# A change to a kernel

A Trainium2 kernel in Tile for eight cores. Each change is traced through the code before it is run; then its result is given, and at the end why.

## The inputs

From the reference program:

~~~python
kernel_name = 'mk_xattn_seq_d1_seqx_r8_172d52'
~~~

The reference program's inputs, by name, type and shape, before any split over the cores:

~~~text
x: bfloat16 [8, 100, 128]
ctx_1024: bfloat16 [8, 1444, 128]
L0_xattn_W_qs: bfloat16 [128, 1024]
L0_xattn_W_ks: bfloat16 [128, 1024]
L0_xattn_W_vs: bfloat16 [128, 1024]
L0_xattn_fc_w: bfloat16 [1024, 128]
L0_xattn_fc_b: bfloat16 [128]
L0_xattn_ln_g: bfloat16 [128]
L0_xattn_ln_b: bfloat16 [128]
~~~

## The kernel

This version passes the check below.

~~~python
import concourse.bass as bass
import concourse.tile as tile
from concourse import mybir
from concourse.masks import make_identity
BF = mybir.dt.bfloat16
F32 = mybir.dt.float32
AF = mybir.ActivationFunctionType
ALU = mybir.AluOpType
PSUM = bass.MemoryType.PSUM
ET = mybir.EngineType
NQ, LK, D, H = 100, 1444, 128, 16
NB, REM = 11, 36
MAIN = NB * 128
LIM = 40.0
def input_shard_spec():
    b = ("core_a", "core_b", "hbm")
    return {"x": (b, None, None), "ctx_1024": (b, None, None)}
def kernel(tc, ins, outs):
    nc = tc.nc
    out = outs[0]
    x, ctx = ins["x"], ins["ctx_1024"]
    wq, wk, wv, fc = (ins["L0_xattn_" + n] for n in ("W_qs", "W_ks", "W_vs", "fc_w"))
    fcb, lng, lnb = (ins["L0_xattn_" + n] for n in ("fc_b", "ln_g", "ln_b"))
    PE, ACT, DVE, POOL = nc.tensor, nc.scalar, nc.vector, nc.gpsimd
    with (
        tc.tile_pool(name="sb", bufs=1) as sb,
        tc.tile_pool(name="pp", bufs=4) as pp,
        tc.tile_pool(name="wk", bufs=2) as wkp,
        tc.tile_pool(name="psS", bufs=4, space=PSUM) as psS,
        tc.tile_pool(name="psO", bufs=2, space=PSUM) as psO,
        tc.tile_pool(name="psM", bufs=2, space=PSUM) as psM,
    ):
        x_sb = sb.tile([NQ, D], BF, name="x_sb")
        wk_sb = [sb.tile([128, n], BF, name=f"wk_sb{n}") for n in (256, 768)]
        wq_sb = [sb.tile([128, n], BF, name=f"wq_sb{n}") for n in (256, 768)]
        wv_sb = sb.tile([128, 1024], BF, name="wv_sb")
        fc_sb = sb.tile([128, 8, D], BF, name="fc_sb")
        c_sb = [sb.tile([128, n, D], BF, name=f"c_sb{n}") for n in (4, NB - 4)]
        ca_sb = sb.tile([128, D], BF, name="ca_sb")
        cb_sb = sb.tile([128, D], BF, name="cb_sb")
        fcb_sb = sb.tile([128, D], BF, name="fcb_sb")
        wvz = sb.tile([128, 8, 2, 128], BF, name="wvz")
        half = [sb.tile([128, 128], BF, name=f"half{i}") for i in range(2)]
        g_sb = sb.tile([NQ, D], BF, name="g_sb")
        b_sb = sb.tile([NQ, D], BF, name="b_sb")
        ident = sb.tile([128, 128], BF, name="ident")
        ones = sb.tile([128, 128], BF, name="ones")
        warm = sb.tile([128, 512], BF, name="warm")
        eps = sb.tile([NQ, 1], F32, name="eps")
        bd0 = [sb.tile([128, 2, NQ], BF, name=f"bd0{pr}") for pr in range(2)]
        bd = [None] + [sb.tile([128, 2, 2, NQ], BF, name=f"bd{q}") for q in range(1, 4)]
        cmain = ctx[0, 0:MAIN, :].rearrange("(p j) d -> p j d", j=NB)
        nc.sync.dma_start(out=x_sb[:], in_=x[0, :, :])
        nc.sync.dma_start(out=wq_sb[0][:], in_=wq[:, 0:256])
        nc.sync.dma_start(out=wk_sb[0][:], in_=wk[:, 0:256])
        nc.sync.dma_start(out=c_sb[0][:], in_=cmain[:, 0:4, :])
        nc.sync.dma_start(out=c_sb[1][:], in_=cmain[:, 4:NB, :])
        nc.sync.dma_start(out=wk_sb[1][:], in_=wk[:, 256:1024])
        nc.sync.dma_start(out=wq_sb[1][:], in_=wq[:, 256:1024])
        nc.sync.dma_start(out=wv_sb[:], in_=wv[:, :])
        nc.sync.dma_start(out=fc_sb[:], in_=fc.rearrange("(p k) d -> k p d", k=128))
        with tc.manual_schedule(engines={ET.Pool, ET.DVE}):
            make_identity(nc, ident[:])
            DVE.memset(warm[:], 0.0)
            DVE.memset(ca_sb[:], 0.0)
            DVE.memset(cb_sb[:], 0.0)
            for pr in range(2):
                DVE.memset(bd0[pr][:], 0.0)
            DVE.memset(fcb_sb[:], 0.0)
            DVE.memset(eps[:], 1e-5)
            DVE.memset(ones[:], 1.0)
            for i in range(2):
                DVE.memset(half[i][:], 0.0)
                DVE.memset(half[i][:, 64 * i:64 * i + 64], 1.0)
            for q in range(1, 4):
                DVE.memset(bd[q][:], 0.0)
            ACT.preload_act_table_set("natural_log_exp_and_others")
            POOL.dma_start(out=ca_sb[0:REM, :], in_=ctx[0, MAIN:LK, :])
            POOL.dma_start(out=cb_sb[64:64 + REM, :], in_=ctx[0, MAIN:LK, :])
            POOL.dma_start(out=fcb_sb[0:1, :], in_=fcb.rearrange("(o d) -> o d", o=1))
            POOL.dma_start(out=g_sb[:], in_=lng[:].partition_broadcast(NQ))
            POOL.dma_start(out=b_sb[:], in_=lnb[:].partition_broadcast(NQ))
            for i in range(2):
                POOL.memset(wvz[:, :, i, 64 * (1 - i):64 * (1 - i) + 64], 0.0)
            wvp = wv_sb[:].rearrange("p (a i c) -> p a i c", a=8, i=2)
            for i in range(2):
                POOL.tensor_copy(wvz[:, :, i, 64 * i:64 * i + 64], wvp[:, :, i, :])
        xT = sb.tile([128, NQ], BF, name="xT")
        wkT0 = [sb.tile([128, 128], BF, name=f"wkT0{pr}") for pr in range(2)]
        wkT = [None] + [sb.tile([128, 2, 128], BF, name=f"wkT{q}") for q in range(1, 4)]
        qT = [sb.tile([128, 400], BF, name=f"qT{q}") for q in range(4)]
        ctxT = [sb.tile([128, n, 128], BF, name=f"ctxT{i}") for i, n in enumerate((4, 4, 5))]
        vo = [sb.tile([128, 2, NQ], BF, name=f"vo{q}") for q in range(4)]
        def blk(j):
            return c_sb[0][:, j, :] if j < 4 else c_sb[1][:, j - 4, :] if j < NB else (ca_sb, cb_sb)[j - NB][:]
        def blkT(j):
            g = min(j // 4, 2)
            return ctxT[g][:, j - 4 * g, :]
        def wcol(w, q, pr):
            c0 = (2 * q + pr) * 128 - (256 if q else 0)
            return w[min(q, 1)][:, c0:c0 + 128]
        def tr_ctx(g, copy, pool, tag, half=None):
            n = 5 if g == 2 else 4
            ks = range(n) if half is None else range(2 * half, 2 * half + 2)
            t = pool.tile([128, len(ks), 128], BF, name="ct_ps", tag=tag)
            for m, k in enumerate(ks):
                PE.transpose(t[:, m, :], blk(4 * g + k), ident[:])
            copy(ctxT[g][:, ks[0]:ks[0] + len(ks), :], t[:])
        def tr_wk(q, copy, pool, tag):
            t = pool.tile([128, 2, 128], BF, name="wkT_ps", tag=tag)
            for pr in range(2):
                PE.transpose(t[:, pr, :], wcol(wk_sb, q, pr), ident[:])
            copy(wkT[q][:], t[:])
        def proj_q(q, copies, pool, tag):
            u = pool.tile([128, 2, NQ], F32, name="qh_ps", tag=tag)
            for pr in range(2):
                PE.matmul(u[:, pr, :], lhsT=wcol(wq_sb, q, pr), rhs=xT[:], start=True, stop=True)
            for i in range(2):
                r = slice(64 * i, 64 * i + 64)
                copies[i](bd[q][r, :, i, :], u[r, :, :])
        def proj_k(q, copies, pool, tag):
            e = pool.tile([128, 2, 200], F32, name="qp_ps", tag=tag)
            for pr in range(2):
                PE.matmul(e[:, pr, :], lhsT=wkT[q][:, pr, :], rhs=bd[q][:, pr, :, :], start=True, stop=True)
            n = 400 // len(copies)
            ef = e[:].rearrange("p a b -> p (a b)")
            for i, cp in enumerate(copies):
                cp(qT[q][:, i * n:(i + 1) * n], ef[:, i * n:(i + 1) * n])
        blocks = [(q, j) for q in range(4) for j in range(NB + 1 - q % 2)]
        N = len(blocks)
        st, P = {}, {}
        def scores(g):
            if g >= N:
                return
            q, j = blocks[g]
            s = st[g] = psS.tile([128, 512], F32, name="s_ps", tag="s")
            PE.matmul(s[:, 0:400], lhsT=blkT(j), rhs=qT[q][:], start=True, stop=j < NB)
            if j == NB:
                PE.matmul(s[:, 0:400], lhsT=blkT(NB + 1), rhs=qT[q + 1][:], start=False, stop=True)
        def expo(g):
            q, j = blocks[g]
            p, k = (q, j // 2), j % 2
            if k == 0:
                if j == NB - 1 and q % 2 == 0:
                    P[p] = rem[q] = rem[q + 1] = sb.tile([128, 2, 400], BF, name=f"Prem{q}")
                else:
                    P[p] = pp.tile([128, 2, 400], BF, name="P", tag="P", bufs=10)
            ACT.activation(P[p][:, k, :], st[g][:, 0:400], AF.Exp, scale=0.125)
        O, rem, acc = {}, {}, {}
        def pv(g):
            q, j = blocks[g]
            if j == 0:
                O[q] = psO.tile([128, 512], F32, name="o_ps", tag="o")
            mm = [(j, P[q, j // 2][:, j % 2, :])]
            if j == 0 and q % 2 == 1:
                mm = [(NB + 1, rem[q][:, 1, :])] + mm
            last = g + 1 == N or blocks[g + 1][0] != q
            for n, (b, p) in enumerate(mm):
                PE.matmul(O[q][:, 0:400], lhsT=blk(b), rhs=p, start=j == 0 and n == 0, stop=last and n == len(mm) - 1)
        def adds(q, k):
            add = lambda o, x, y: DVE.tensor_tensor(o, x, y, op=ALU.add)
            r = slice(64, 64 + REM) if q % 2 else slice(0, REM)
            if q == 3:
                if k == 1:
                    a = acc[q, "a"] = wkp.tile([128, 2, 400], BF, name="acca")
                    add(a[:], P[q, k - 1][:], P[q, k][:])
                    add(a[r, 0, :], a[r, 0, :], rem[q][r, 1, :])
                if 2 <= k <= 4:
                    a = acc[q, "a"]
                    add(a[:], a[:], P[q, k][:])
                if k == 4:
                    f = acc[q] = wkp.tile([128, 400], BF, name="accf")
                    add(f[:], a[:, 0, :], a[:, 1, :])
                return
            if k == 1:
                acc[q, "b"] = wkp.tile([128, 2, 400], BF, name="accb")
                POOL.tensor_tensor(acc[q, "b"][:], P[q, k - 1][:], P[q, k][:], op=ALU.add)
            if k == 3:
                acc[q, "a"] = wkp.tile([128, 2, 400], BF, name="acca")
                add(acc[q, "a"][:], P[q, k - 1][:], P[q, k][:])
                add(acc[q, "a"][:], acc[q, "a"][:], acc[q, "b"][:])
            if k == 4:
                a = acc[q, "a"]
                f = acc[q] = wkp.tile([128, 400], BF, name="accf")
                add(a[:], a[:], P[q, k][:])
                add(f[:], a[:, 0, :], a[:, 1, :])
                if q % 2 == 1:
                    add(f[r, :], f[r, :], rem[q][r, 1, :])
            if k == 5:
                f = acc[q]
                add(f[:], f[:], P[q, k][:, 0, :])
                if q % 2 == 0:
                    add(f[r, :], f[r, :], rem[q][r, 1, :])
        ob = {}
        def evac(q, copies):
            ob[q] = wkp.tile([128, 400], BF, name="ob")
            n = 400 // len(copies)
            for i, cp in enumerate(copies):
                cp(ob[q][:, i * n:(i + 1) * n], O[q][:, i * n:(i + 1) * n])
        fin = {}
        def finish_pe(q, between=lambda: None):
            l = psM.tile([128, 2, NQ], F32, name="l_ps", tag="m")
            v = psM.tile([128, 2, NQ], F32, name="v_ps", tag="m")
            fin[q] = l, v
            denom = [acc[q][:]] + ([P[3, 5][:, 0, :]] if q == 3 else [])
            mm = [(i, f.rearrange("p (a i n) -> p a i n", a=2, i=2)[:, :, i, :]) for f in denom for i in range(2)]
            for n, (i, f) in enumerate(mm):
                PE.matmul(l[:], lhsT=half[i][:], rhs=f, start=n == 0, stop=n == len(mm) - 1)
            between()
            for pr in range(2):
                for i in range(2):
                    c = 2 * pr + i
                    PE.matmul(v[:, pr, :], lhsT=wvz[:, 2 * q + pr, i, :], rhs=ob[q][:, c * NQ:(c + 1) * NQ], start=i == 0, stop=i == 1)
        rng = sb.tile([128, 4], F32, name="rng")
        okb = sb.tile([128, 4], BF, name="okb")
        okc = sb.tile([1, 1], mybir.dt.int32, name="okc")
        def finish_ln(q):
            l, v = fin[q]
            ri = wkp.tile([128, 2, NQ], F32, name="ri")
            ln = wkp.tile([128, 2, NQ], F32, name="ln")
            ACT.activation(ln[:], l[:], AF.Ln)
            ACT.activation(ri[:], ln[:], AF.Exp, scale=-1.0)
            DVE.tensor_tensor(vo[q][:], v[:], ri[:], op=ALU.mult)
            DVE.tensor_reduce(rng[:, q:q + 1], ln[:], axis=mybir.AxisListType.XY, op=ALU.max, apply_absolute_value=True)
        V, A = DVE.tensor_copy, ACT.copy
        with tc.manual_schedule(engines={ET.PE, ET.Activation, ET.DVE}):
            wps = psO.tile([128, 512], F32, name="w_ps", tag="o")
            def fill(n, cols=64):
                for _ in range(n):
                    PE.matmul(wps[:, 0:cols], lhsT=warm[:, 0:128], rhs=warm[:, 0:cols], start=True, stop=True)
            fill(3, 512)
            fill(6)
            t = psS.tile([128, NQ], BF, name="xT_ps", tag="s")
            PE.transpose(t[:], x_sb[:], ident[0:NQ, 0:NQ])
            V(xT[:], t[:])
            fill(8)
            half_of = list(enumerate((V, A)))
            for pr, cp in half_of:
                u = (psS, psM)[pr].tile([128, NQ], F32, name="u_ps", tag="sm"[pr])
                PE.matmul(u[:], lhsT=wcol(wq_sb, 0, pr), rhs=xT[:], start=True, stop=True)
                for i in range(2):
                    r = slice(64 * i, 64 * i + 64)
                    cp(bd0[pr][r, i, :], u[r, :])
            fill(2)
            for pr, cp in half_of:
                t = (psM, psO)[pr].tile([128, 128], BF, name="wkT0_ps", tag="mo"[pr])
                PE.transpose(t[:], wcol(wk_sb, 0, pr), ident[:])
                cp(wkT0[pr][:], t[:])
            fill(5)
            tr_ctx(0, A, psS, "s", 0)
            for pr, cp in half_of:
                e = (psS, psM)[pr].tile([128, 200], F32, name="e_ps", tag="sm"[pr])
                PE.matmul(e[:], lhsT=wkT0[pr][:], rhs=bd0[pr][:], start=True, stop=True)
                cp(qT[0][:, 200 * pr:200 * pr + 200], e[:])
            tr_ctx(0, V, psM, "m", 1)
            fill(4)
            scores(0)
            scores(1)
            tr_ctx(1, V, psM, "m")
            scores(2)
            tr_ctx(2, V, psM, "m")
            def ypairs(p0, p1):
                for p in range(p0, p1):
                    PE.matmul(y[:], lhsT=vo[p // 2][:, p % 2, :], rhs=fc_sb[:, p, :], start=False, stop=p == 7)
            for g in range(N):
                q, j = blocks[g]
                last = g + 1 == N or blocks[g + 1][0] != q
                k = j // 2
                expo(g)
                scores(g + 3)
                pv(g)
                if last and q < 3:
                    evac(q, (V,))
                if j % 2 == 0 and not last:
                    continue
                adds(q, k)
                if q == 0:
                    if k == 0:
                        tr_wk(1, V, psM, "m")
                        proj_q(1, (V, V), psM, "m")
                    if k == 1: proj_k(1, (V,), psM, "m")
                    if k == 3: tr_wk(2, V, psM, "m")
                    if k == 4: proj_q(2, (V, V), psM, "m")
                if q == 1:
                    if k == 0: proj_k(2, (V,), psM, "m")
                    if k == 1: tr_wk(3, V, psM, "m")
                    if k == 2: finish_pe(0)
                    if k == 3: proj_q(3, (V, V), psM, "m")
                    if k == 4:
                        finish_ln(0)
                        proj_k(3, (V,), psM, "m")
                if q > 1:
                    if k == 1: finish_pe(q - 1)
                    if k == 2 and q == 2: finish_ln(1)
            finish_ln(2)
            evac(3, (V,))
            y = psS.tile([NQ, D], F32, name="y_ps", tag="s")
            def early():
                PE.matmul(y[:], lhsT=xT[:], rhs=ident[:], start=True, stop=False)
                PE.matmul(y[:], lhsT=ones[:, 0:NQ], rhs=fcb_sb[:], start=False, stop=False)
                ypairs(0, 4)
            finish_pe(3, early)
            ypairs(4, 6)
            finish_ln(3)
            ypairs(6, 8)
            bs = sb.tile([NQ, 6], F32, name="bs")
            mv = sb.tile([NQ, 2], F32, name="mv")
            DVE.bn_stats(bs[:], y[:])
            DVE.tensor_scalar(okb[:], rng[:], LIM, None, op0=ALU.is_le)
            okp = psM.tile([1, 4], F32, name="ok_ps", tag="m")
            PE.matmul(okp[:], lhsT=ones[:, 0:1], rhs=okb[:], start=True, stop=True)
            DVE.bn_aggr(mv[:], bs[:])
            rs = sb.tile([NQ, 1], F32, name="rs")
            ACT.activation(rs[:], mv[:, 1:2], AF.Ln, bias=eps[:])
            ACT.activation(rs[:], rs[:], AF.Exp, scale=-0.5)
            yt = sb.tile([NQ, D], F32, name="yt")
            DVE.scalar_tensor_tensor(yt[:], y[:], mv[:, 0:1], g_sb[:], op0=ALU.subtract, op1=ALU.mult)
            DVE.tensor_reduce(okc[:], okp[:], axis=mybir.AxisListType.X, op=ALU.min)
            mine = sb.tile([NQ, D], BF, name="mine")
            DVE.scalar_tensor_tensor(mine[:], yt[:], rs[:], b_sb[:], op0=ALU.mult, op1=ALU.add)
        flag = nc.values_load(okc[:], engines=(ET.PE, ET.Activation, ET.Pool))
        with tc.If(flag < 128):
            POOL.memset(mine[:], 0.0)
        every = sb.tile([NQ // 2, 8, 2 * D], BF, name="every")
        with tc.collective(replica_groups=[list(range(8))], shared_outs=[every[:]], sems=1) as cc:
            (recv,) = cc.sems
            cc.remote_dma_broadcast_einops(every[:], mine[:], remote_sem=recv, repeat="R (p k) f -> S p R (k f)", sizes=dict(k=2))
            cc.wait_inc(recv, 16, acquire=[every[:]])
        nc.sync.dma_start(out=out.rearrange("r (p k) d -> p r (k d)", k=2), in_=every[:])
~~~

## The check

Each version is built for the chip and then run in the instruction-level simulator with its race detector on. The run must end, and the outputs must be finite and agree with the reference within bounds. A version can fail by a data race, a semaphore race, a deadlock, NaN or inf, wrong values, a read of memory that it has not written, or a refusal by the build. The simulator fills memory that was never written with NaN and refuses most reads of bytes that still belong to an earlier tile. Tile gives a tile its slot at its first write; tiles of one tag take their slots in the order in which the code first writes them, while other ready work may be reordered; a deadlock over slots is found when the kernel is built.

## Change 1, to the kernel above

~~~diff
--- before.py
+++ after.py
@@ -26,6 +26,7 @@
         tc.tile_pool(name="sb", bufs=1) as sb,
         tc.tile_pool(name="pp", bufs=4) as pp,
         tc.tile_pool(name="wk", bufs=2) as wkp,
+        tc.tile_pool(name="lnp", bufs=4) as lnp,
         tc.tile_pool(name="psS", bufs=4, space=PSUM) as psS,
         tc.tile_pool(name="psO", bufs=2, space=PSUM) as psO,
         tc.tile_pool(name="psM", bufs=2, space=PSUM) as psM,
@@ -168,9 +169,6 @@
                 if 2 <= k <= 4:
                     a = acc[q, "a"]
                     add(a[:], a[:], P[q, k][:])
-                if k == 4:
-                    f = acc[q] = wkp.tile([128, 400], BF, name="accf")
-                    add(f[:], a[:, 0, :], a[:, 1, :])
                 return
             if k == 1:
                 acc[q, "b"] = wkp.tile([128, 2, 400], BF, name="accb")
@@ -202,7 +200,7 @@
             l = psM.tile([128, 2, NQ], F32, name="l_ps", tag="m")
             v = psM.tile([128, 2, NQ], F32, name="v_ps", tag="m")
             fin[q] = l, v
-            denom = [acc[q][:]] + ([P[3, 5][:, 0, :]] if q == 3 else [])
+            denom = [acc[q][:]] if q < 3 else [P[3, 5][:, 0, :], acc[3, "a"][:, 0, :], acc[3, "a"][:, 1, :]]
             mm = [(i, f.rearrange("p (a i n) -> p a i n", a=2, i=2)[:, :, i, :]) for f in denom for i in range(2)]
             for n, (i, f) in enumerate(mm):
                 PE.matmul(l[:], lhsT=half[i][:], rhs=f, start=n == 0, stop=n == len(mm) - 1)
@@ -211,17 +209,24 @@
                 for i in range(2):
                     c = 2 * pr + i
                     PE.matmul(v[:, pr, :], lhsT=wvz[:, 2 * q + pr, i, :], rhs=ob[q][:, c * NQ:(c + 1) * NQ], start=i == 0, stop=i == 1)
-        rng = sb.tile([128, 4], F32, name="rng")
-        okb = sb.tile([128, 4], BF, name="okb")
+        rng = sb.tile([128, 2], F32, name="rng")
+        okb = sb.tile([128, 2], BF, name="okb")
         okc = sb.tile([1, 1], mybir.dt.int32, name="okc")
         def finish_ln(q):
             l, v = fin[q]
             ri = wkp.tile([128, 2, NQ], F32, name="ri")
-            ln = wkp.tile([128, 2, NQ], F32, name="ln")
+            ln = lnp.tile([128, 2, NQ], F32, name="ln")
             ACT.activation(ln[:], l[:], AF.Ln)
             ACT.activation(ri[:], ln[:], AF.Exp, scale=-1.0)
             DVE.tensor_tensor(vo[q][:], v[:], ri[:], op=ALU.mult)
-            DVE.tensor_reduce(rng[:, q:q + 1], ln[:], axis=mybir.AxisListType.XY, op=ALU.max, apply_absolute_value=True)
+            if q == 0:
+                fin["ln"] = ln
+            elif q < 3:
+                m = lnp.tile([128, 2, NQ], F32, name="lnm")
+                POOL.tensor_tensor(m[:], fin["ln"][:], ln[:], op=ALU.abs_max)
+                fin["ln"] = m
+            if q > 1:
+                DVE.tensor_reduce(rng[:, q - 2:q - 1], (fin["ln"] if q == 2 else ln)[:], axis=mybir.AxisListType.XY, op=ALU.max, apply_absolute_value=True)
         V, A = DVE.tensor_copy, ACT.copy
         with tc.manual_schedule(engines={ET.PE, ET.Activation, ET.DVE}):
             wps = psO.tile([128, 512], F32, name="w_ps", tag="o")
@@ -278,22 +283,22 @@
                     if k == 0:
                         tr_wk(1, V, psM, "m")
                         proj_q(1, (V, V), psM, "m")
-                    if k == 1: proj_k(1, (V,), psM, "m")
+                    if k == 2: proj_k(1, (A,), psM, "m")
                     if k == 3: tr_wk(2, V, psM, "m")
                     if k == 4: proj_q(2, (V, V), psM, "m")
                 if q == 1:
-                    if k == 0: proj_k(2, (V,), psM, "m")
+                    if k == 0: proj_k(2, (A,), psM, "m")
                     if k == 1: tr_wk(3, V, psM, "m")
                     if k == 2: finish_pe(0)
-                    if k == 3: proj_q(3, (V, V), psM, "m")
-                    if k == 4:
+                    if k == 3:
                         finish_ln(0)
-                        proj_k(3, (V,), psM, "m")
+                        proj_q(3, (V, V), psM, "m")
+                    if k == 5: proj_k(3, (A,), psM, "m")
                 if q > 1:
-                    if k == 1: finish_pe(q - 1)
-                    if k == 2 and q == 2: finish_ln(1)
+                    if k == 2: finish_pe(q - 1)
+                    if k == 3 and q == 2: finish_ln(1)
+            evac(3, (V,))
             finish_ln(2)
-            evac(3, (V,))
             y = psS.tile([NQ, D], F32, name="y_ps", tag="s")
             def early():
                 PE.matmul(y[:], lhsT=xT[:], rhs=ident[:], start=True, stop=False)
@@ -307,7 +312,7 @@
             mv = sb.tile([NQ, 2], F32, name="mv")
             DVE.bn_stats(bs[:], y[:])
             DVE.tensor_scalar(okb[:], rng[:], LIM, None, op0=ALU.is_le)
-            okp = psM.tile([1, 4], F32, name="ok_ps", tag="m")
+            okp = psM.tile([1, 2], F32, name="ok_ps", tag="m")
             PE.matmul(okp[:], lhsT=ones[:, 0:1], rhs=okb[:], start=True, stop=True)
             DVE.bn_aggr(mv[:], bs[:])
             rs = sb.tile([NQ, 1], F32, name="rs")
~~~

### Trace

1. The hunks in order.
 - New SBUF pool `lnp`, bufs=4.
 - `adds` for q=3: the `accf` tile is dropped.
 - `finish_pe`: for q=3 `denom` becomes `P[3,5][:,0,:]` and both halves of `acc[3,"a"]`.
 - `rng` and `okb` shrink to [128, 2]. `ln` moves to `lnp`, and a POOL `abs_max` into `lnm` is added. `tensor_reduce` runs only for q=2 and q=3, into column q-2.
 - Loop: `proj_k(1)` moves from k=1 to k=2, with its copy on ACT. `proj_k(2)` copies on ACT. `finish_ln(0)` moves to k=3, ahead of `proj_q(3)`. `proj_k(3)` moves to k=5 on ACT. `finish_pe(q-1)` moves to k=2 and `finish_ln(1)` to k=3. `evac(3)` goes before `finish_ln(2)`.
 - `okp` becomes [1, 2].

2. Block numbering. Even q has 12 blocks (j 0..11), odd q has 11 (j 0..10), so N=46, with starts at g=0, 12, 23, 35. The tail of the body runs when j is odd or the block is last: k=0..5 for every q, with k=5 at j=11 (even q) or j=10 (odd q). So `if k == 5: proj_k(3, ...)` does run, at g=22.

3. Is `qT[1]` written before its first read? The first reader is `scores(11)`, whose second matmul uses `qT[q + 1]`; it is issued at g=8. `proj_k(1)` is issued at g=5, so the write comes first. `qT[2]`: `proj_k(2)` at g=13, first reader `scores(23)` at g=20. `qT[3]`: `proj_k(3)` at g=22, first reader `scores(34)` at g=31. Their inputs: `bd[1]` and `wkT[1]` at g=1; `wkT[2]` at g=7 and `bd[2]` at g=9; `wkT[3]` at g=15 and `bd[3]` at g=19. All precede.

4. Can the ACT copy be stuck in the ordered ACT queue? At g=5 the order is `expo(5)`, then PE `scores(8)`, `pv(5)`, the two `e` matmuls, then the ACT copy, then `expo(6)`. The `e` matmuls need earlier DVE copies and a psM slot. `scores(8)` needs the psS slot of an s tile already consumed by an earlier `expo`. Nothing there depends on `expo(6)`. The copy reads F32 PSUM and writes BF SBUF, which the Trainium skill's PSUM page allows ScalarE. The same order holds at g=13 and g=22.

5. psM slots (bufs=2, tag "m") through q=1: `e2` at g=13, `t3` at g=15, `l0` and `v0` at g=17, `u3` at g=19, `e3` at g=22. `l0` follows the release of `e2` or an earlier tile, by an ACT copy already queued. At g=19 the ACT queue has `expo(19)`, `Ln(l0)`, `Exp`; DVE has `adds(1,3)`, the `vo[0]` multiply, then the two copies of `u3`. `u3` needs the slot of `l0`, freed by `Ln`, which needs only PE work issued earlier. `e3` needs `v0`'s slot, freed by the multiply, which sits in DVE before `u3`'s copies. No cycle arises.

6. psM in q=2 and q=3: `l1`, `v1` at g=28 (j=5), read at g=30 by `finish_ln(1)`. `l2`, `v2` at g=40, read by `finish_ln(2)` after the loop. No "m" tile is asked for between. Then `l3` and `v3` take the slots freed by `Ln(l2)` and the `vo[2]` multiply; both are queued ahead of anything waiting on `finish_pe(3)`. `evac(3)` on DVE now precedes that multiply, but it waits only for `pv(45)`, issued in the loop. `okp` comes after `finish_ln(3)`, which reads both `l3` and `v3`.

7. Does a later `finish_pe` read a recycled `ob` or `accf`? `ob` has 2 slots: `ob[2]` replaces `ob[0]` (read at g=17), and `ob[3]` replaces `ob[1]` (read at g=28), with evacs at g=34 and after the loop. `accf`: `acc[2]` first written at q=2 k=4 (g=32), replacing `acc[0]`. `acc[1]` is read at g=28 and not replaced, as the q=3 tile is gone. Every old reader is issued earlier.

8. Denominator for q=3. `acc[3,"a"]` is P[3,0]+P[3,1] plus `rem` rows 64..99 in half 0, then P[3,2], P[3,3], P[3,4]. That covers j=0..9 and the remainder. `P[3,5][:,0,:]` is j=10, written by `expo(45)`. Half 1 of P[3,5] is never written, and only half 0 is read. There are 6 matmuls, start at n=0 and stop at n=5; each rearranged operand is [128, 2, 100] against `l` [128, 2, 100]. Skipping one BF rounding keeps the value. The conditional never evaluates `acc[3]`. `acca` goes slots 0,1,0,1, and q=3's tile has no successor.

9. `accf` readers elsewhere: `acc[q][:]` only for q<3; the early `return` for q=3 remains. Closed.

10. The guard. finish_ln(0) stores ln0; finish_ln(1) makes m1 = abs_max(ln0, ln1); finish_ln(2) makes m2 = abs_max(m1, ln2), and column 0 is reduced from m2. finish_ln(3) reduces ln3 into column 1. Both columns of `rng` are written before `okb` reads them. All four denominators are covered, and `okp` counts 128 per column when in range, so `flag < 128` keeps its meaning. The string key "ln" does not collide with integer keys of `fin`.

11. Is the POOL operand set legal? `m`, `ln` and `fin["ln"]` are SBUF F32 [128, 2, 100], so no PSUM operand is involved. The Trainium skill lists elementwise max among tile ops and calls GPSIMD merely slower; it does not say whether `abs_max` is refused there. No printed line refuses it. Here `m`, `ln` and `fin["ln"]` all start at partition 0, so each Q7 core reads and writes its own 16 partitions and these Pool instructions do not cross cores.

12. Lifetimes and order for Pool. `ln` has 4 tiles on 4 slots, `lnm` 2 on 4: no reuse. The DVE reduction for q=2 reads `m2`, whose producer waits on ACT's `Ln(l2)` and on m1. Pool has no work there that waits on DVE beyond that point. Were Pool to take m1 ahead of `accb` of q=2, m1 needs only ACT's `Ln(l1)`, which depends on PE work at g=28 and not on that `accb`; no loop forms. Tile tracks these accesses and supplies the waits.

13. Space: `lnp` adds 8 × 800 B and `wkp` loses 1600 B and less, a growth under 5 KiB per partition against ≈208 KiB usable; the printed tiles are far below that.

14. Weighing. No unordered access, stale slot or cycle was found. The riskiest new access is the DVE reduction of `lnm` written on Pool, closed by Tile's dependency on the tile and by unshared slots. The residual doubt is builder acceptance of `abs_max` on Pool. The forecast is that the version passes.

Verdict before the run: it passes the check (chance of passing: 86 in 100).

### Result

The version was refused by the build.

~~~text
AssertionError: tensor_tensor on nc.gpsimd: abs_max with in0 dt.float32, in1 dt.float32 and out dt.float32 has no Pool-engine datapath: with a floating-point out the Pool engine runs only pow, or add, subtract and mult on floating-point inputs (neuron-cc: NCC_IBIR766 "the Pool engine only supports pow/add/subtract/mult for float TensorTensor", or NCC_IXCG966 / NCC_IXCG083 when in0 is a 32- or 64-bit integer); use nc.vector.tensor_tensor
~~~

## Trying a fix

The build refuses `POOL.tensor_tensor(m[:], fin["ln"][:], ln[:], op=ALU.abs_max)`: both inputs and the output are float32, and with a floating-point output the Pool engine runs only pow, or add, subtract and mult. Step 11 of the trace took legality from the operands lying in SBUF and left the operator open, which is what decides here. `finish_ln(1)` is the first call to reach this line, and `finish_ln(2)` reaches it again. The repair has to supply the same absolute maximum on an engine that has it. The message names `nc.vector.tensor_tensor`, so the operation moves to `DVE`; a sum or product on Pool would alter the bound that `LIM` tests. The other Pool `tensor_tensor`, for `accb`, is a bfloat16 add and needs no mending.

~~~diff
--- before.py
+++ after.py
@@ -224,5 +224,5 @@
             elif q < 3:
                 m = lnp.tile([128, 2, NQ], F32, name="lnm")
-                POOL.tensor_tensor(m[:], fin["ln"][:], ln[:], op=ALU.abs_max)
+                DVE.tensor_tensor(m[:], fin["ln"][:], ln[:], op=ALU.abs_max)
                 fin["ln"] = m
             if q > 1:
~~~

The refused operation no longer runs on Pool, and the values of `m`, `rng` and the guard stay as designed. The operation now has a fixed place in the DVE order, after the `vo` multiply; it waits only for `Ln`, which that multiply already needs through `ri`, so no new cycle arises. Both inputs start at partition 0, and `lnp` has unshared slots. What remains is a later fault that this refusal hid, in the moved projections or the psM slots. Chance of passing: 88 in 100.

The patched version stopped with an error in the simulator.

~~~text
concourse.bass_interp.WorkerFailure: Worker process crashed during simulation: 1 (exit code 1), 2 (exit code 1), 3 (exit code 1), 4 (exit code 1), 5 (exit code 1), 6 (exit code 1), 7 (exit code 1), 8 (exit code 1)
Worker 1 raised NotImplementedError: DVE TensorTensor out=[dt.float32@lnm_522_set:[[200, 128], [1, 200]]] in=[dt.float32@ln_433_set:[[200, 128], [1, 200]], dt.float32@ln_518_set:[[200, 128], [1, 200]]] op=AluOpType.abs_max  update:S[DVE_88]+=2 layer=timed_kernel: abs_max has no VectorE implementation on trn2 (neuron-cc rejects it); use GpSimd
(The other workers' errors are in this exception's `raised`, and on stderr.)
~~~

### A second try, on top of the first

The run shows that the first try removed the build refusal, but its patch fell short: it moved `abs_max` to an engine that lacks it too. Worker 1 stops at the DVE TensorTensor on `lnm_522_set`, whose float32 inputs are `ln_433_set` and `ln_518_set`, with "abs_max has no VectorE implementation on trn2". The advice to use GpSimd meets the first message again. So neither engine takes this elementwise operation on float32, and the fault lies in merging the logarithms pairwise with `abs_max`. The repair has to supply one absolute maximum over q = 0, 1 and 2 without it. `DVE.tensor_reduce` with `apply_absolute_value=True` already does that in the passing kernel, so the logarithms go side by side into one tile, and the call at q = 2 reduces three of them together. The two reductions and two columns remain.

~~~diff
--- before.py
+++ after.py
@@ -27,5 +27,5 @@
         tc.tile_pool(name="pp", bufs=4) as pp,
         tc.tile_pool(name="wk", bufs=2) as wkp,
-        tc.tile_pool(name="lnp", bufs=4) as lnp,
+        tc.tile_pool(name="lnp", bufs=1) as lnp,
         tc.tile_pool(name="psS", bufs=4, space=PSUM) as psS,
         tc.tile_pool(name="psO", bufs=2, space=PSUM) as psO,
@@ -211,4 +211,5 @@
                     PE.matmul(v[:, pr, :], lhsT=wvz[:, 2 * q + pr, i, :], rhs=ob[q][:, c * NQ:(c + 1) * NQ], start=i == 0, stop=i == 1)
         rng = sb.tile([128, 2], F32, name="rng")
+        lns = lnp.tile([128, 4, 2, NQ], F32, name="lns")
         okb = sb.tile([128, 2], BF, name="okb")
         okc = sb.tile([1, 1], mybir.dt.int32, name="okc")
@@ -216,16 +217,11 @@
             l, v = fin[q]
             ri = wkp.tile([128, 2, NQ], F32, name="ri")
-            ln = lnp.tile([128, 2, NQ], F32, name="ln")
-            ACT.activation(ln[:], l[:], AF.Ln)
-            ACT.activation(ri[:], ln[:], AF.Exp, scale=-1.0)
+            ln = lns[:, q, :, :]
+            ACT.activation(ln, l[:], AF.Ln)
+            ACT.activation(ri[:], ln, AF.Exp, scale=-1.0)
             DVE.tensor_tensor(vo[q][:], v[:], ri[:], op=ALU.mult)
-            if q == 0:
-                fin["ln"] = ln
-            elif q < 3:
-                m = lnp.tile([128, 2, NQ], F32, name="lnm")
-                DVE.tensor_tensor(m[:], fin["ln"][:], ln[:], op=ALU.abs_max)
-                fin["ln"] = m
             if q > 1:
-                DVE.tensor_reduce(rng[:, q - 2:q - 1], (fin["ln"] if q == 2 else ln)[:], axis=mybir.AxisListType.XY, op=ALU.max, apply_absolute_value=True)
+                w = lns[:, 0:3, :, :].rearrange("p q a n -> p q (a n)") if q == 2 else ln
+                DVE.tensor_reduce(rng[:, q - 2:q - 1], w, axis=mybir.AxisListType.XY, op=ALU.max, apply_absolute_value=True)
         V, A = DVE.tensor_copy, ACT.copy
         with tc.manual_schedule(engines={ET.PE, ET.Activation, ET.DVE}):
~~~

No `abs_max` is left. Each `Ln` writes its own 200 floats of `lns`, and the q = 2 reduction reads exactly the three written parts, as a [128, 3, 200] operand; q = 3 reads the fourth. The tile takes 3200 bytes per partition, less than the 6400 that `lnp` held before. New risks are the four-dimensional slice and its rearrange. A fault in the moved projections could still be hidden, though the trace found no cycle there. Chance of passing: 88 in 100.

The patched version passed the check.

The run confirms that a reduction over `lns` passes where the elementwise `abs_max` could not be used; the patched version was not run on a chip. The patch cures the fault for the check: the same absolute maximum is computed and `LIM` is unchanged. It gives up the Pool share of the guard, since DVE now reduces 600 values per partition at q = 2. The first try's "on an engine that has it" was false of DVE: the simulator has no `abs_max` there. The moved projections were not tested alone.

## Why change 1 failed

The deciding rule comes from the build's message: a Pool `tensor_tensor` with floating-point output has a short list of operators, and `abs_max` is not on it. The simulator's message adds a second rule: on trn2 VectorE has no elementwise `abs_max` either.

Before the change the guard took its maxima with `DVE.tensor_reduce(... op=ALU.max, apply_absolute_value=True)`, and the one Pool `tensor_tensor` used `op=ALU.add`, so neither rule was touched.

On a chip. The build refuses this version, so no program exists and nothing reaches a chip.

The trace in hindsight. Step 11 reached the right line and closed it wrongly: "calls GPSIMD merely slower", then "No printed line refuses it". It tested memory space, shape and core mapping, then took the absence of a refusal as permission. Advice about engine choice is no evidence that an engine runs a given operator. The printed sign was that the passing kernel uses `abs_max` nowhere: its Pool `tensor_tensor` is an add and its absolute maximum is a reduction. A new opcode needed positive evidence on its engine. The first try repeated the slip on DVE, resting on the message's suggestion of `nc.vector.tensor_tensor`, and the simulator refused it.

Step 14 kept "builder acceptance of `abs_max` on Pool" as a residual doubt yet named a DVE read as the riskiest access.

Step 13 is loose: `wkp` loses exactly 2 × 800 = 1600 B, so the net growth is 6400 − 1600 = 4800 B before padding; `accf` keeps its slots. The counts of steps 2, 7 and 8 hold.

To carry over. When a change moves an elementwise operation to Pool, check the opcode together with the input and output dtypes: per the build's message a `tensor_tensor` with a float output allows only `pow`, or `add`, `subtract` and `mult` on float inputs, and a page calling the engine slower does not license another opcode. A message that suggests another engine does not show that this engine has the operator; a form that the passing kernel already uses does.
